# A change to a kernel

A Trainium2 kernel in Tile for eight cores. Each change is traced through the code before it is run; then its result is given, and at the end why.

## The inputs

From the reference program:

~~~python
kernel_name = 'mk_seq_postln_d1_jaxref_r4_46268c'
~~~

The reference program's inputs, by name, type and shape, before any split over the cores:

~~~text
L0_attn_x: bfloat16 [1, 4096, 256]
L0_attn_W_attn: bfloat16 [256, 768]
L0_attn_b_attn: bfloat16 [768]
L0_attn_W_proj: bfloat16 [256, 256]
L0_attn_b_proj: bfloat16 [256]
L0_ffn_w1_w: bfloat16 [1024, 256]
L0_ffn_w1_s: bfloat16 [1024]
L0_ffn_w2_w: bfloat16 [1024, 256]
L0_ffn_w2_s: bfloat16 [1024]
L0_ffn_h1_w: bfloat16 [1024, 1024]
L0_ffn_h1_s: bfloat16 [1024]
L0_ffn_h2_w: bfloat16 [1024, 1024]
L0_ffn_h2_s: bfloat16 [1024]
L0_ffn_w3_w: bfloat16 [256, 1024]
L0_ffn_w3_s: bfloat16 [256]
~~~

## The kernel

This version passes the check below. Lines that stand in the diff are not repeated here, as marked.

~~~python
import ml_dtypes
import numpy as np
import concourse.bass as bass
import concourse.tile as tile
from concourse import mybir
BF = mybir.dt.bfloat16
F32 = mybir.dt.float32
ACT = mybir.ActivationFunctionType
ALU = mybir.AluOpType
T, C, H, D, HID = 4096, 256, 16, 16, 1024
NR = 8
# ... lines 12 to 88 stand in the diff
        tc.tile_pool(name="small", bufs=4) as small,
        tc.tile_pool(name="pp", bufs=3) as ppool,
        tc.tile_pool(name="sps", bufs=3, space=bass.MemoryType.PSUM) as sps,
        tc.tile_pool(name="accps", bufs=1, space=bass.MemoryType.PSUM) as accps,
# ... lines 93 to 109 stand in the diff
        QT = per.tile([128, 4, 512], BF, name="QT")
        V = per.tile([128, 32, 16, 18], BF, name="V")
        yT = per.tile([128, 4, 512], BF, name="yT")
        z32 = per.tile([128, 4, 256], F32, name="z32")
        zT = per.tile([128, 2, 512], BF, name="zT")
        w1T = per.tile([128, 2, HID], BF, name="w1T")
        w2T = per.tile([128, 2, HID], BF, name="w2T")
# ... lines 117 to 272 stand in the diff
            ve = small.tile([128, 1], F32, name="ve")
            rstd = small.tile([128, 1], F32, name="rstd")
            nc.vector.bn_stats(st[:], r)
            nc.vector.bn_aggr(mv[:], st[:])
            nc.vector.tensor_scalar(out=ve[:], in0=mv[:, 1:2], scalar1=1e-5, scalar2=None, op0=ALU.add)
            nc.gpsimd.tensor_tensor(out=rstd[:], in0=ve[:], in1=mhalf[:], op=ALU.pow)
            return mv, rstd
        def u_proj(c):
            def f():
                ps = genps.tile([128, 256], F32, name="psk", tag="gen")
                for g in range(4):
                    nc.tensor.matmul(
                        ps[:], lhsT=yT[:, g, 128 * c : 128 * c + 128], rhs=wp[:, g, :], start=(g == 0), stop=(g == 3)
                    )
                r = rot.tile([128, 256], F32, name="r1", tag="r1")
                nc.vector.tensor_tensor(out=r[:], in0=ps[:], in1=xown[:, c, :], op=ALU.add)
                mv, rstd = layernorm_stats(r[:])
                nc.vector.tensor_scalar(
                    out=z32[:, c, :], in0=r[:], scalar1=mv[:, 0:1], scalar2=rstd[:, 0:1], op0=ALU.subtract, op1=ALU.mult
                )
# ... lines 293 to 299 stand in the diff
                ps = genps.tile([128, 2, 128], BF, name="psx", tag="gen")
# ... lines 301 to 307 stand in the diff
            g2 = rot.tile([128, 8, 384], BF, name="g2", tag="fb", bufs=2)
            pre = rot.tile([128, 8, 384], F32, name="pre", tag="wn_h", bufs=1)
            units = []
            def ua(o):
                def f():
                    ps = sps.tile([128, 2, 512], F32, name="sc", tag="sc")
                    for q, w in ((0, w1T), (1, w2T)):
                        for k in range(2):
                            nc.tensor.matmul(
                                ps[:, q, 0:n], lhsT=w[:, k, 128 * o : 128 * o + 128], rhs=zT[:, k, t0 : t0 + n],
# ... lines 318 to 342 stand in the diff
                        for k in range(8):
                            nc.tensor.matmul(
# ... lines 345 to 352 stand in the diff
                    lo = 128 * c - t0
                    for k in range(8):
                        nc.tensor.matmul(ps[:], lhsT=g2[:, k, lo : lo + 128], rhs=w3T[:, k, :], start=(k == 0), stop=(k == 7))
                    r = rot.tile([128, 256], F32, name="r1", tag="r1")
                    nc.vector.tensor_tensor(out=r[:], in0=ps[:], in1=z32[:, c, :], op=ALU.add)
                    mv, rstd = layernorm_stats(r[:])
# ... lines 359 to 380 stand in the diff
            for g in range(4):
                ts = _tiles(c, g)
                for i, t in enumerate(ts):
                    seq.append((c, g, t, i == 0, i == len(ts) - 1))
        pt = {}
        accs = {}
# ... lines 387 to 421 stand in the diff
                    )
                    started.add(h)
            if last:
                ysb = rot.tile([128, 128], F32, name="ysb", tag="ysb")
                nc.vector.tensor_copy(ysb[:], acc[:, 128 * g : 128 * g + 128])
                den = rot.tile([128, 128], F32, name="den", tag="den")
                nc.vector.stream_shuffle(den[:], ysb[:], [16] * 32)
                rec = rot.tile([128, 128], F32, name="rec", tag="rec")
                nc.vector.reciprocal(rec[:], den[:])
                nc.vector.tensor_tensor(out=yT[:, g, 128 * c : 128 * c + 128], in0=ysb[:], in1=rec[:], op=ALU.mult)
                if g == 3:
                    bg[:0] = [u_proj(c), u_zT(c)]
        started = set()
        acc = accps.tile([128, 512], F32, name="acc")
# ... lines 436 to 476 stand in the diff
            j = 0
            while j < n:
                for q in (j + 1, j + 2):
# ... lines 480 to 486 stand in the diff
                for q in (j, j + 1):
                    if q < n:
                        pv(q)
                        if seq[q][4] and seq[q][1] == 3 and seq[q][0] == 2:
# ... lines 491 to 506 stand in the diff
                every[:], res[:].rearrange("p b c -> p (b c)"), remote_sem=recv, repeat="R p f -> S p R f"
            )
            cc.wait_inc(recv, 16, acquire=[every[:]])
        ov = out.rearrange("o (b u r) c -> u (o b) r c", b=4, u=128, r=8)
        ev = every[:].rearrange("p r (b c) -> p b r c", b=4)
        for b in range(4):
            (nc.sync if b % 2 else nc.scalar).dma_start(out=ov[:, b], in_=ev[:, b])
~~~

## The check

Each version is built for the chip and then run in the instruction-level simulator with its race detector on. The run must end, and the outputs must be finite and agree with the reference within bounds. A version can fail by a data race, a semaphore race, a deadlock, NaN or inf, wrong values, a read of memory that it has not written, or a refusal by the build. The simulator fills memory that was never written with NaN and refuses most reads of bytes that still belong to an earlier tile. Tile gives a tile its slot at its first write; tiles of one tag take their slots in the order in which the code first writes them, while other ready work may be reordered; a deadlock over slots is found when the kernel is built.

## Change 1, to the kernel above

~~~diff
--- before.py
+++ after.py
@@ -12,77 +12,90 @@
 NEG = -30000.0
 def input_shard_spec() -> dict[str, tuple]:
     return {}
-def _np_bf(a):
-    return np.asarray(a, dtype=np.float32).astype(ml_dtypes.bfloat16)
 def _consts():
-    ident = np.eye(128)
-    onehot = np.zeros((128, 16))
-    for s in range(4):
-        onehot[32 * s + np.arange(16), np.arange(16)] = 1
-    mask = np.zeros((NR, 128, 128))
-    p = np.arange(128)
+    mask = np.zeros((NR, 128, 16))
+    p = np.arange(128)[:, None]
     for r in range(NR):
-        for s in range(4):
-            for w in range(16):
-                mask[r, 32 * s + w, :] = np.where(p > 8 * w + r, NEG, 0.0)
+        mask[r] = np.where(p > 8 * np.arange(16)[None, :] + r, 0.0, 1.0)
     j = np.arange(512)
-    posk = np.stack([(j >> 4) << 4, j & 15, np.ones(512)])
-    posq = np.zeros((NR, 3, 512))
-    u = np.arange(512)
-    for r in range(NR):
-        i = 8 * u + r
-        posq[r] = np.stack([(i >> 4) << 4, i & 15, np.ones(512)])
-    ek = np.zeros((3, 8, 4, 128))
-    eq = np.zeros((3, 4, 128))
+    i0 = 8 * np.arange(512)
+    augk = np.zeros((128, 4, 512))
+    augq = np.zeros((128, 4, 512))
+    kc = np.zeros((128, 8, 4))
+    qc = np.zeros((NR, 128, 4))
     for g in range(4):
         for s in range(4):
             slope = 2.0 ** -(4 * g + s + 1)
             b = 32 * s + 16
-            ek[0, :, g, b] = slope
-            ek[2, :, g, b] = slope * 512 * np.arange(8)
-            ek[1, :, g, b + 1] = slope
-            ek[2, :, g, b + 2] = 1
-            ek[2, :, g, b + 3] = 1
-            eq[2, g, b] = 4
-            eq[2, g, b + 1] = 4
-            eq[0, g, b + 2] = -4 * slope
-            eq[1, g, b + 3] = -4 * slope
-    return dict(ident=ident, onehot=onehot, mask=mask, posk=posk, posq=posq, ek=ek, eq=eq)
-def _segments(c, h):
-    segs = []
-    for t in range(8):
-        segs.append((8 * c + t, 16 * t, 128, True))
-    full = [(kb, 0, 128, False) for kb in range(8 * c)]
-    return full + segs
-def _banks(c, h):
+            augk[b, g] = slope * ((j >> 4) << 4)
+            kc[b, :, g] = slope * 512 * np.arange(8)
+            augk[b + 1, g] = slope * (j & 15)
+            augk[b + 2 : b + 4, g] = 1
+            augq[b : b + 2, g] = 1
+            augq[b + 2, g] = -slope * ((i0 >> 4) << 4)
+            augq[b + 3, g] = -slope * (i0 & 15)
+            qc[:, b + 3, g] = -slope * np.arange(NR)
+    f32 = dict(kc=kc.astype(np.float32), qc=qc.astype(np.float32))
+    bf = dict(ident=np.eye(128), mask=mask, augk=augk, augq=augq)
+    bf = {k: np.asarray(v, dtype=np.float32).astype(ml_dtypes.bfloat16) for k, v in bf.items()}
+    return bf | f32
+WIN = [None] * 16
+def _head_banks(c, h):
+    w = WIN[h]
+    items = []
+    for kb in range(8 * c + 8):
+        a = max(0, 16 * (kb - 8 * c))
+        b = 128 if w is None else min(128, 16 * (kb - 8 * c) + 16 + w // 8)
+        if b > a:
+            items.append((kb, a, b))
+    wide = [x for x in items if x[0] < 8 * c]
+    diag = {kb - 8 * c: (kb, a, b) for kb, a, b in items if kb >= 8 * c}
+    order = (0, 1, 7, 2, 6, 3, 5, 4) if w is None else range(8)
     banks, cur, n = [], [], 0
-    for kb, a, b, diag in _segments(c, h):
-        while a < b:
-            if n == 512:
-                banks.append((h, cur, n))
-                cur, n = [], 0
-            w = min(b - a, 512 - n)
-            cur.append((kb, a, a + w, diag, n))
-            n += w
-            a += w
-            diag = False
-    if n:
-        banks.append((h, cur, n))
-    return banks
+    for kb, a, b in wide + [diag[t] for t in order]:
+        if n + b - a > 512:
+            banks.append((h, cur, n))
+            cur, n = [], 0
+        cur.append((kb, a, b, n))
+        n += b - a
+    banks.append((h, cur, n))
+    return [(h, segs, n, [o for kb, a, b, o in segs if kb >= 8 * c]) for h, segs, n in banks]
+def _runs(offs):
+    offs = sorted(offs)
+    runs = []
+    while offs:
+        best = [offs[0]]
+        for o in offs[1:]:
+            st = o - offs[0]
+            r = [offs[0]]
+            while r[-1] + st in offs:
+                r.append(r[-1] + st)
+            if len(r) > len(best):
+                best = r
+        runs.append((best[0], best[1] - best[0] if len(best) > 1 else 16, len(best)))
+        offs = [o for o in offs if o not in best]
+    return runs
 def _tiles(c, g):
-    per = [_banks(c, 4 * g + s) for s in range(4)]
+    per = [_head_banks(c, 4 * g + s) for s in range(4)]
     order = []
     for k in range(max(map(len, per))):
         for s in range(4):
             if k < len(per[s]):
                 order.append(per[s][k])
-    order.sort(key=lambda b: b[2] != 512)
+    order.sort(key=lambda b: -b[2])
     return [order[i : i + 2] for i in range(0, len(order), 2)]
 def kernel(tc: tile.TileContext, ins: dict, outs: list) -> None:
     nc = tc.nc
+    def bass_strided(p, bi, nb, o, st, ct):
+        if o + st * ct <= 512:
+            v = p[:, bi : bi + nb, o : o + st * ct]
+            return v.rearrange("p b (k s) -> p b k s", s=st)[:, :, :, 0:16]
+        lo = 512 - st * ct
+        v = p[:, bi : bi + nb, lo:512]
+        return v.rearrange("p b (k s) -> p b k s", s=st)[:, :, :, o - lo : o - lo + 16]
     x = ins["L0_attn_x"]
     out = outs[0]
-    cst = {k: nc.inline_tensor(_np_bf(v), name="cst_" + k) for k, v in _consts().items()}
+    cst = {k: nc.inline_tensor(v, name="cst_" + k) for k, v in _consts().items()}
     with (
         tc.tile_pool(name="per", bufs=1) as per,
         tc.tile_pool(name="rot", bufs=2) as rot,
@@ -93,17 +106,20 @@
         tc.tile_pool(name="genps", bufs=1, space=bass.MemoryType.PSUM) as genps,
     ):
         ident = per.tile([128, 128], BF, name="ident")
-        onehot = per.tile([128, 16], BF, name="onehot")
-        mask = per.tile([128, 128], BF, name="mask")
-        posk = per.tile([128, 512], BF, name="posk")
-        posq = per.tile([128, 512], BF, name="posq")
-        ek = per.tile([128, 8, 4, 128], BF, name="ek")
-        eq = per.tile([128, 4, 128], BF, name="eq")
+        mask = per.tile([128, 16], BF, name="mask")
+        augk = per.tile([128, 4, 512], BF, name="augk")
+        augq = per.tile([128, 4, 512], BF, name="augq")
+        kct = per.tile([128, 8, 4], F32, name="kct")
+        qct = per.tile([128, 4], F32, name="qct")
+        kc = per.tile([128, 8, 4], F32, name="kc")
+        qc = per.tile([128, 4], F32, name="qc")
+        bcol = per.tile([128, 12], BF, name="bcol")
+        bprow = per.tile([1, 256], BF, name="bprow")
+        cprow = per.tile([1, 256], BF, name="cprow")
         wa = per.tile([128, 2, 768], BF, name="wa")
         wq = per.tile([128, 2, 16, 32], BF, name="wq")
         wk = per.tile([128, 2, 16, 32], BF, name="wk")
         wp = per.tile([128, 4, 256], BF, name="wp")
-        bvb = per.tile([128, 256], BF, name="bvb")
         xown = per.tile([128, 4, 256], BF, name="xown")
         xownT = per.tile([128, 2, 512], BF, name="xownT")
         KT = per.tile([128, 4, T], BF, name="KT")
@@ -117,156 +133,133 @@
         h1T = per.tile([128, 8, HID], BF, name="h1T")
         h2T = per.tile([128, 8, HID], BF, name="h2T")
         w3T = per.tile([128, 8, C], BF, name="w3T")
+        ws = per.tile([128, 4, 8], BF, name="ws")
+        wsf = per.tile([128, 3, 8], F32, name="wsf")
+        s3b = per.tile([128, 256], BF, name="s3b")
         res = per.tile([128, 4, 256], BF, name="res")
-        eps = per.tile([128, 1], F32, name="eps")
         mhalf = per.tile([128, 1], F32, name="mhalf")
         pid = nc.sync.partition_id()
-        xnat = []
-        for ch in range(4):
-            xn = rot.tile([128, 8, 256], BF, name="xn", tag="xn")
-            xnat.append(xn)
+        xs = x.rearrange("o t c -> (o t) c")
+        xTs = {}
+        def load_xT(sc):
+            xTs[sc] = rot.tile([128, 2, 512], BF, name="xT", tag="xT", bufs=8)
+            nc.sync.dma_start_transpose(out=xTs[sc][:], in_=xs[512 * sc : 512 * sc + 512, :])
         wattn = ins["L0_attn_W_attn"]
-        def load_x(ch, eng, halves=2):
-            xv = x.rearrange("o (k p) c -> p (o k) c", p=128)
-            hw = 8 // halves
-            for q in range(halves):
-                eng.dma_start(
-                    out=xnat[ch][:, q * hw : q * hw + hw, :],
-                    in_=xv[:, 8 * ch + q * hw : 8 * ch + q * hw + hw, :],
-                )
-        load_x(0, nc.sync)
+        battn = ins["L0_attn_b_attn"]
         nc.scalar.dma_start(out=wa[:], in_=wattn.rearrange("(k p) n -> p k n", p=128))
-        nc.scalar.dma_start(out=ident[:], in_=cst["ident"][:, :])
+        load_xT(0)
         xr = x.rearrange("o (b u r) c -> (o r) u b c", b=4, u=128, r=8)
         nc.sync.dma_start(out=xown[:], in_=xr[bass.ds(pid, 1)].rearrange("o u b c -> (o u) b c"))
-        nc.gpsimd.memset(posk[:], 0.0)
-        nc.gpsimd.memset(posq[:], 0.0)
-        nc.vector.memset(ek[:], 0.0)
-        nc.gpsimd.memset(eq[:], 0.0)
+        nc.scalar.dma_start(out=augk[:, 0:2], in_=cst["augk"][:, 0:2, :])
+        load_xT(1)
+        nc.scalar.dma_start(out=kct[:], in_=cst["kc"][:, :, :])
+        nc.scalar.dma_start(out=augq[:], in_=cst["augq"][:, :, :])
+        nc.sync.dma_start(out=qct[:], in_=cst["qc"][bass.ds(pid, 1)].rearrange("o p c -> (o p) c"))
+        nc.sync.dma_start(out=mask[:], in_=cst["mask"][bass.ds(pid, 1)].rearrange("o p c -> (o p) c"))
+        nc.scalar.dma_start(out=augk[:, 2:4], in_=cst["augk"][:, 2:4, :])
+        nc.scalar.dma_start(out=ident[:], in_=cst["ident"][:, :])
+        nc.vector.memset(wk[:], 0.0)
         nc.vector.memset(wq[:], 0.0)
-        nc.vector.memset(wk[:], 0.0)
+        nc.vector.memset(bcol[:], 0.0)
+        bview = battn.rearrange("(t g s d) -> s d (t g)", t=3, g=4, s=4)
+        for s in range(4):
+            nc.gpsimd.dma_start(out=bcol[32 * s : 32 * s + 16, :], in_=bview[s])
+        nc.gpsimd.memset(V[:, :, :, 16:17], 1.0)
         nc.gpsimd.memset(wp[:], 0.0)
-        nc.vector.memset(eps[:], 1e-5)
         nc.vector.memset(mhalf[:], -0.5)
-        nc.scalar.dma_start(out=posk[0:3, :], in_=cst["posk"][:, :])
-        nc.scalar.dma_start(out=ek[0:3], in_=cst["ek"][:, :, :, :])
-        nc.scalar.dma_start(out=eq[0:3], in_=cst["eq"][:, :, :])
-        nc.sync.dma_start(out=posq[0:3, :], in_=cst["posq"][bass.ds(pid, 1)].rearrange("o p c -> (o p) c"))
-        nc.sync.dma_start(out=mask[:], in_=cst["mask"][bass.ds(pid, 1)].rearrange("o p c -> (o p) c"))
-        nc.scalar.dma_start(out=onehot[:], in_=cst["onehot"][:, :])
-        battn = ins["L0_attn_b_attn"]
-        nc.gpsimd.dma_start(
-            out=eq[2:3].rearrange("o g (s d) -> o (g s) d", s=4)[:, :, 0:16],
-            in_=battn[0:256].rearrange("(o h d) -> o h d", o=1, d=16),
-        )
+        wav = wa[:].rearrange("p k (t h d) -> p k t h d", t=3, d=16)
+        for k in range(2):
+            nc.vector.tensor_copy(wk[:, k, :, 0:16], wav[:, k, 1])
+        for k in range(2):
+            nc.vector.tensor_scalar(out=wq[:, k, :, 0:16], in0=wav[:, k, 0], scalar1=0.25, scalar2=None, op0=ALU.mult)
         for sc in range(8):
-            nc.gpsimd.dma_start(
-                out=ek[2:3, sc].rearrange("o g (s d) -> o (g s) d", s=4)[:, :, 0:16],
-                in_=battn[256:512].rearrange("(o h d) -> o h d", o=1, d=16),
-            )
-        nc.gpsimd.dma_start(out=bvb[:], in_=battn[512:768].rearrange("(o n) -> o n", o=1).partition_broadcast(128) if False else battn[512:768].rearrange("(o n) -> o n", o=1).to_broadcast([128, 256]))
+            nc.vector.tensor_tensor(out=kc[:, sc, :], in0=kct[:, sc, :], in1=bcol[:, 4:8], op=ALU.add)
+        nc.vector.scalar_tensor_tensor(out=qc[:], in0=bcol[:, 0:4], scalar=0.25, in1=qct[:], op0=ALU.mult, op1=ALU.add)
         wproj = ins["L0_attn_W_proj"].rearrange("(g s d) n -> s d g n", g=4, s=4)
         for s in range(4):
             nc.gpsimd.dma_start(out=wp[32 * s : 32 * s + 16], in_=wproj[s])
-        nc.gpsimd.dma_start(out=wp[16:17, 0, :], in_=ins["L0_attn_b_proj"].rearrange("(o n) -> o n", o=1))
-        for ch in range(4):
-            nc.gpsimd.memset(V[:, 8 * ch : 8 * ch + 8], 0.0)
-            nc.gpsimd.memset(V[:, 8 * ch : 8 * ch + 8, :, 16:17], 1.0)
-        wav = wa[:].rearrange("p k (t h d) -> p k t h d", t=3, d=16)
-        for k in range(2):
-            nc.vector.tensor_copy(wk[:, k, :, 0:16], wav[:, k, 1])
-            nc.vector.tensor_copy(wq[:, k, :, 0:16], wav[:, k, 0])
-        wn = {}
-        for nm, key, nt, wd in (("w1", "w1", 8, 256), ("w2", "w2", 8, 256), ("h1", "h1", 8, 1024), ("h2", "h2", 8, 1024), ("w3", "w3", 2, 1024)):
-            wn[nm] = rot.tile([128, nt, wd], BF, name="wn_" + nm, tag="wn_h" if wd == 1024 and nt == 8 else "wn_s", bufs=1 if wd == 1024 and nt == 8 else 3)
-            wn[nm + "s"] = small.tile([128, nt], BF, name="ws_" + nm, tag="ws", bufs=5)
-            wn[nm + "f"] = small.tile([128, nt], F32, name="wf_" + nm, tag="wf", bufs=5)
-        def load_w(nm):
-            nc.sync.dma_start(out=wn[nm][:], in_=ins["L0_ffn_%s_w" % nm].rearrange("(t p) i -> p t i", p=128))
-            nc.sync.dma_start(out=wn[nm + "s"][:], in_=ins["L0_ffn_%s_s" % nm].rearrange("(t p) -> p t", p=128))
-        def scale_w(nm):
-            nt = 2 if nm == "w3" else 8
-            nc.vector.tensor_scalar(
-                out=wn[nm + "f"][:], in0=wn[nm + "s"][:], scalar1=0.5 if nm == "w2" else 1.0, scalar2=None, op0=ALU.mult
-            )
-            for t in range(nt):
-                nc.gpsimd.tensor_scalar(
-                    out=wn[nm][:, t, :], in0=wn[nm][:, t, :], scalar1=wn[nm + "f"][:, t : t + 1], scalar2=1.0,
-                    op0=ALU.mult, op1=ALU.mult,
-                )
-        xTs = {}
-        def u_xT(sc):
+        nc.gpsimd.dma_start(out=bprow[:], in_=ins["L0_attn_b_proj"].rearrange("(o n) -> o n", o=1))
+        for q, nm in enumerate(("w1", "w2", "h1", "h2")):
+            nc.gpsimd.dma_start(out=ws[:, q, :], in_=ins["L0_ffn_%s_s" % nm].rearrange("(t p) -> p t", p=128))
+        nc.gpsimd.dma_start(
+            out=s3b[:], in_=ins["L0_ffn_w3_s"].rearrange("(o n) -> o n", o=1).to_broadcast([128, 256])
+        )
+        xownr = x.rearrange("o (q r) c -> (o r) q c", r=8)
+        nc.sync.dma_start_transpose(out=xownT[:], in_=xownr[bass.ds(pid, 1)].rearrange("o q c -> (o q) c"))
+        for sc in range(2, 8):
+            load_xT(sc)
+        for nm, dst in (("w1", w1T), ("w2", w2T), ("h1", h1T), ("h2", h2T), ("w3", w3T)):
+            wsrc = ins["L0_ffn_%s_w" % nm]
+            rows = wsrc.shape[0]
+            st = 512 if rows > 512 else rows
+            for q in range(0, rows, st):
+                nc.sync.dma_start_transpose(out=dst[:, :, q : q + st], in_=wsrc[q : q + st, :])
+        wkv = wk[:].rearrange("p k h d -> p k (h d)")
+        wqv = wq[:].rearrange("p k h d -> p k (h d)")
+        def u_K(sc, gp):
             def f():
-                ch, hf = divmod(sc, 2)
-                ps = genps.tile([128, 2, 512], BF, name="psx", tag="gen")
-                for k in range(2):
-                    for b in range(4):
-                        nc.tensor.transpose(
-                            ps[:, k, 128 * b : 128 * b + 128], xnat[ch][:, 4 * hf + b, 128 * k : 128 * k + 128], ident[:]
-                        )
-                xTs[sc] = rot.tile([128, 2, 512], BF, name="xT", tag="xT", bufs=2)
-                nc.vector.tensor_copy(xTs[sc][:], ps[:])
-            return f
-        def u_K(sc, g):
-            def f():
-                ps = genps.tile([128, 512], F32, name="psk", tag="gen")
-                wkv = wk[:].rearrange("p k h d -> p k (h d)")
-                for k in range(2):
-                    nc.tensor.matmul(
-                        ps[:], lhsT=wkv[:, k, 128 * g : 128 * g + 128], rhs=xTs[sc][:, k, :],
-                        start=(k == 0), stop=False,
-                    )
-                nc.tensor.matmul(ps[:], lhsT=ek[:, sc, g, :], rhs=posk[:], start=False, stop=True)
-                nc.vector.tensor_copy(KT[:, g, 512 * sc : 512 * sc + 512], ps[:])
-            return f
-        def u_V(kb2):
-            def f():
-                ps = genps.tile([128, 2, 256], F32, name="psv", tag="gen")
-                for b in range(2):
+                ps = sps.tile([128, 2, 512], F32, name="sc", tag="sc")
+                for q in range(2):
+                    g = 2 * gp + q
                     for k in range(2):
                         nc.tensor.matmul(
-                            ps[:, b, :], lhsT=xTs[kb2 // 4][:, k, 128 * ((kb2 + b) % 4) : 128 * ((kb2 + b) % 4) + 128], rhs=wa[:, k, 512:768],
+                            ps[:, q, :], lhsT=wkv[:, k, 128 * g : 128 * g + 128], rhs=xTs[sc][:, k, :],
                             start=(k == 0), stop=(k == 1),
                         )
-                for b in range(2):
-                    nc.vector.tensor_tensor(
-                        out=V[:, kb2 + b, :, 0:16], in0=ps[:, b].rearrange("p (h d) -> p h d", d=16),
-                        in1=bvb[:].rearrange("p (h d) -> p h d", d=16), op=ALU.add,
-                    )
-            return f
-        def u_xownT():
-            ps = genps.tile([128, 2, 512], BF, name="psx", tag="gen")
-            for k in range(2):
+                for q in range(2):
+                    g = 2 * gp + q
+                    nc.vector.scalar_tensor_tensor(
+                        out=KT[:, g, 512 * sc : 512 * sc + 512], in0=ps[:, q, :], scalar=kc[:, sc, g : g + 1],
+                        in1=augk[:, g, :], op0=ALU.add, op1=ALU.add,
+                    )
+            return 0.86, f
+        def u_V(sc, on_act=False):
+            def f():
+                ps = sps.tile([128, 4, 256], F32, name="scv", tag="sc")
                 for b in range(4):
-                    nc.tensor.transpose(ps[:, k, 128 * b : 128 * b + 128], xown[:, b, 128 * k : 128 * k + 128], ident[:])
-            nc.vector.tensor_copy(xownT[:], ps[:])
-        def u_Q(g):
+                    for k in range(2):
+                        nc.tensor.matmul(
+                            ps[:, b, :], lhsT=xTs[sc][:, k, 128 * b : 128 * b + 128], rhs=wa[:, k, 512:768],
+                            start=(k == 0), stop=(k == 1),
+                        )
+                dst = V[:, 4 * sc : 4 * sc + 4, :, 0:16]
+                src = ps[:].rearrange("p b (h d) -> p b h d", d=16)
+                if on_act:
+                    nc.scalar.copy(out=dst, in_=src)
+                else:
+                    nc.vector.tensor_copy(dst, src)
+            return 0.86, f
+        def u_Q(gp):
             def f():
-                ps = genps.tile([128, 512], F32, name="psk", tag="gen")
-                wqv = wq[:].rearrange("p k h d -> p k (h d)")
-                for k in range(2):
-                    nc.tensor.matmul(
-                        ps[:], lhsT=wqv[:, k, 128 * g : 128 * g + 128], rhs=xownT[:, k, :], start=(k == 0), stop=False
-                    )
-                nc.tensor.matmul(ps[:], lhsT=eq[:, g, :], rhs=posq[:], start=False, stop=True)
-                nc.vector.tensor_scalar(out=QT[:, g, :], in0=ps[:], scalar1=0.25, scalar2=None, op0=ALU.mult)
-            return f
-        def u_wT(nm, dst, it, o0):
-            def f():
-                nt = min(8, 2 if nm == "w3" else 8)
-                ps = genps.tile([128, 8, 128], BF, name="psx", tag="gen")
-                if nm == "w3":
-                    for a in range(4):
-                        for o in range(2):
-                            nc.tensor.transpose(
-                                ps[:, 2 * a + o, :], wn[nm][:, o, 128 * (it + a) : 128 * (it + a) + 128], ident[:]
-                            )
-                    nc.vector.tensor_copy(dst[:, it : it + 4, :].rearrange("p a c -> p (a c)"), ps[:].rearrange("p a c -> p (a c)"))
-                else:
-                    for o in range(8):
-                        nc.tensor.transpose(ps[:, o, :], wn[nm][:, o, 128 * it : 128 * it + 128], ident[:])
-                    nc.vector.tensor_copy(dst[:, it, :], ps[:].rearrange("p a c -> p (a c)"))
-            return f
+                ps = sps.tile([128, 2, 512], F32, name="sc", tag="sc")
+                for q in range(2):
+                    g = 2 * gp + q
+                    for k in range(2):
+                        nc.tensor.matmul(
+                            ps[:, q, :], lhsT=wqv[:, k, 128 * g : 128 * g + 128], rhs=xownT[:, k, :],
+                            start=(k == 0), stop=(k == 1),
+                        )
+                for q in range(2):
+                    g = 2 * gp + q
+                    nc.vector.scalar_tensor_tensor(
+                        out=QT[:, g, :], in0=ps[:, q, :], scalar=qc[:, g : g + 1], in1=augq[:, g, :],
+                        op0=ALU.add, op1=ALU.add,
+                    )
+            return 0.86, f
+        def u_consts():
+            ps = genps.tile([128, 256], F32, name="psk", tag="gen")
+            for g in range(4):
+                nc.tensor.matmul(ps[0:1, :], lhsT=bcol[:, 8 + g : 9 + g], rhs=wp[:, g, :], start=(g == 0), stop=(g == 3))
+            nc.vector.tensor_tensor(out=cprow[:], in0=ps[0:1, :], in1=bprow[:], op=ALU.add)
+            nc.gpsimd.dma_start(out=wp[16:17, 0, :], in_=cprow[:])
+            nc.vector.tensor_scalar(out=s1h[:], in0=ws[:, 0, :], scalar1=0.5, scalar2=None, op0=ALU.mult)
+            nc.vector.scalar_tensor_tensor(
+                out=wsf[:, 0, :], in0=ws[:, 0, :], scalar=0.5, in1=ws[:, 1, :], op0=ALU.mult, op1=ALU.mult
+            )
+            nc.vector.tensor_copy(wsf[:, 1:3, :], ws[:, 2:4, :])
+            for k in range(8):
+                nc.vector.tensor_tensor(out=w3T[:, k, :], in0=w3T[:, k, :], in1=s3b[:], op=ALU.mult)
+        s1h = per.tile([128, 8], F32, name="s1h")
         def layernorm_stats(r):
             st = small.tile([128, 6], F32, name="st")
             mv = small.tile([128, 2], F32, name="mv")
@@ -293,7 +286,7 @@
                 zb = rot.tile([128, 256], BF, name="zb", tag="zb")
                 nc.vector.tensor_copy(zb[:], z32[:, c, :])
                 zbs[c] = zb
-            return f
+            return 0.45, f
         zbs = {}
         def u_zT(c):
             def f():
@@ -301,7 +294,7 @@
                 for k in range(2):
                     nc.tensor.transpose(ps[:, k, :], zbs[c][:, 128 * k : 128 * k + 128], ident[:])
                 nc.vector.tensor_copy(zT[:, :, 128 * c : 128 * c + 128], ps[:])
-            return f
+            return 0.2, f
         def ffn_units(t0, n, tailmode):
             hb = rot.tile([128, 8, 384], BF, name="hb", tag="fb", bufs=2)
             g1 = rot.tile([128, 8, 384], BF, name="g1", tag="fb", bufs=2)
@@ -318,25 +311,30 @@
                                 start=(k == 0), stop=(k == 1),
                             )
                     th = rot.tile([128, 384], F32, name="th", tag="th")
-                    nc.scalar.activation(th[:, :n], ps[:, 0, 0:n], ACT.Tanh, scale=0.5)
+                    nc.scalar.activation(th[:, :n], ps[:, 0, 0:n], ACT.Tanh, scale=s1h[:, o : o + 1])
                     a = rot.tile([128, 384], F32, name="a", tag="a")
                     nc.vector.scalar_tensor_tensor(
                         out=a[:, :n], in0=th[:, :n], scalar=1.0, in1=ps[:, 0, 0:n], op0=ALU.add, op1=ALU.mult
                     )
-                    nc.vector.tensor_tensor(out=hb[:, o, :n], in0=a[:, :n], in1=ps[:, 1, 0:n], op=ALU.mult)
-                return f
-            def ub(w, src, dst, o):
+                    nc.vector.scalar_tensor_tensor(
+                        out=hb[:, o, :n], in0=a[:, :n], scalar=wsf[:, 0, o : o + 1], in1=ps[:, 1, 0:n],
+                        op0=ALU.mult, op1=ALU.mult,
+                    )
+                return 4 * n / 2400.0 + 0.02, f
+            def ub(li, w, src, dst, o):
                 def f():
                     ps = genps.tile([128, 512], F32, name="psk", tag="gen")
                     for k in range(8):
                         nc.tensor.matmul(
                             ps[:, 0:n], lhsT=w[:, k, 128 * o : 128 * o + 128], rhs=src[:, k, :n], start=(k == 0), stop=(k == 7)
                         )
-                    nc.vector.tensor_copy(pre[:, o, :n], ps[:, 0:n])
+                    nc.vector.tensor_scalar(
+                        out=pre[:, o, :n], in0=ps[:, 0:n], scalar1=wsf[:, li, o : o + 1], scalar2=None, op0=ALU.mult
+                    )
                     if o == 7:
                         nc.scalar.activation(dst[:, :, :n], pre[:, :, :n], ACT.Gelu)
-                return f
-            def ub_tail(w, src, dst, o4):
+                return 8 * n / 2400.0 + 0.04, f
+            def ub_tail(li, w, src, dst, o4):
                 def f():
                     ps = sps.tile([128, 4, 128], F32, name="sct", tag="sc")
                     for o in range(4):
@@ -345,8 +343,11 @@
                                 ps[:, o, :], lhsT=w[:, k, 128 * (o4 + o) : 128 * (o4 + o) + 128], rhs=src[:, k, :n],
                                 start=(k == 0), stop=(k == 7),
                             )
-                    nc.scalar.activation(dst[:, o4 : o4 + 4, :n], ps[:], ACT.Gelu)
-                return f
+                    for o in range(4):
+                        nc.scalar.activation(
+                            dst[:, o4 + o, :n], ps[:, o, :], ACT.Gelu, scale=wsf[:, li, o4 + o : o4 + o + 1]
+                        )
+                return 1.8, f
             def uc(c):
                 def f():
                     ps = genps.tile([128, 256], F32, name="psk", tag="gen")
@@ -359,22 +360,20 @@
                     nc.vector.tensor_scalar(
                         out=res[:, c, :], in0=r[:], scalar1=mv[:, 0:1], scalar2=rstd[:, 0:1], op0=ALU.subtract, op1=ALU.mult
                     )
-                return f
+                return 0.9, f
             units += [ua(o) for o in range(8)]
             if tailmode:
-                units += [ub_tail(h1T, hb, g1, o) for o in (0, 4)]
-                units += [ub_tail(h2T, g1, g2, o) for o in (0, 4)]
+                units += [ub_tail(1, h1T, hb, g1, o) for o in (0, 4)]
+                units += [ub_tail(2, h2T, g1, g2, o) for o in (0, 4)]
             else:
-                units += [ub(h1T, hb, g1, o) for o in range(8)]
-                units += [ub(h2T, g1, g2, o) for o in range(8)]
+                units += [ub(1, h1T, hb, g1, o) for o in range(8)]
+                units += [ub(2, h2T, g1, g2, o) for o in range(8)]
             units += [uc(c) for c in range(t0 // 128, (t0 + n) // 128)]
             return units
         def kv_units(ch):
             us = []
             for sc in (2 * ch, 2 * ch + 1):
-                us.append(u_xT(sc))
-                us += [u_K(sc, g) for g in range(4)]
-                us += [u_V(4 * sc), u_V(4 * sc + 2)]
+                us += [u_K(sc, 0), u_K(sc, 1), u_V(sc)]
             return us
         seq = []
         for c in range(4):
@@ -387,35 +386,46 @@
         def qk(i):
             c, g, banks, _, _ = seq[i]
             ps = sps.tile([128, 2, 512], F32, name="sc", tag="sc")
-            for bi, (h, segs, n) in enumerate(banks):
+            for bi, (h, segs, n, _) in enumerate(banks):
                 s = 32 * (h % 4)
-                for kb, a, b, diag, off in segs:
+                for kb, a, b, off in segs:
                     nc.tensor.matmul(
                         ps[:, bi, off : off + b - a], lhsT=KT[s : s + 32, g, 128 * kb : 128 * kb + 128],
-                        rhs=QT[s : s + 32, g, 128 * c + a : 128 * c + b], start=True, stop=not diag, tile_position=(s, 0),
+                        rhs=QT[s : s + 32, g, 128 * c + a : 128 * c + b], start=True, stop=True, tile_position=(s, 0),
                         skip_group_check=True,
                     )
-                    if diag:
-                        nc.tensor.matmul(
-                            ps[:, bi, off : off + 16], lhsT=mask[s : s + 32, :], rhs=onehot[s : s + 32, :],
-                            start=False, stop=True, tile_position=(s, 0), skip_group_check=True,
-                        )
             p = ppool.tile([128, 2, 512], BF, name="p", tag="p")
-            n0, n1 = banks[0][2], banks[1][2]
+            n0 = banks[0][2]
+            n1 = banks[1][2] if len(banks) > 1 else 0
             if n0 == n1:
                 nc.scalar.activation(p[:, :, 0:n0], ps[:, :, 0:n0], ACT.Exp)
+            elif n0 == 512 and n1:
+                pf, sf = p[:].rearrange("p b n -> p (b n)"), ps[:].rearrange("p b n -> p (b n)")
+                nc.scalar.activation(pf[:, 0 : n0 + n1], sf[:, 0 : n0 + n1], ACT.Exp)
             else:
                 nc.scalar.activation(p[:, 0, 0:n0], ps[:, 0, 0:n0], ACT.Exp)
-                nc.scalar.activation(p[:, 1, 0:n1], ps[:, 1, 0:n1], ACT.Exp)
+                if n1:
+                    nc.scalar.activation(p[:, 1, 0:n1], ps[:, 1, 0:n1], ACT.Exp)
+            same = len(banks) > 1 and banks[0][3] == banks[1][3]
+            for bi in (0,) if same else range(len(banks)):
+                nb = 2 if same else 1
+                for o, st, ct in _runs(banks[bi][3]):
+                    m = mask[:].unsqueeze(1).unsqueeze(1).to_broadcast([128, nb, ct, 16])
+                    pv_ = p[:, bi : bi + nb, o : o + 16] if ct == 1 else None
+                    if ct == 1:
+                        pv_ = p[:, bi : bi + nb, o : o + 16].unsqueeze(2)
+                    else:
+                        pv_ = bass_strided(p, bi, nb, o, st, ct)
+                    nc.gpsimd.tensor_tensor(out=pv_, in0=pv_, in1=m, op=ALU.mult)
             pt[i] = p
         def pv(i):
             c, g, banks, first, last = seq[i]
             if first:
                 started.clear()
             p = pt.pop(i)
-            for bi, (h, segs, n) in enumerate(banks):
+            for bi, (h, segs, n, _) in enumerate(banks):
                 s = 32 * (h % 4)
-                for kb, a, b, diag, off in segs:
+                for kb, a, b, off in segs:
                     nc.tensor.matmul(
                         acc[s : s + 17, 128 * g + a : 128 * g + b], lhsT=V[:, kb, h, 0:17], rhs=p[:, bi, off : off + b - a],
                         start=h not in started, stop=True, tile_position=(0, s), skip_group_check=True,
@@ -436,41 +446,16 @@
         nc.vector.memset(acc[:], 0.0)
         bg = []
         with tc.manual_schedule(engines={mybir.EngineType.PE, mybir.EngineType.Activation}):
-            for u in kv_units(0)[:7]:
-                u()
-            u_xownT()
-            for g in range(4):
-                u_Q(g)()
-            for u in kv_units(0)[7:]:
-                u()
-            load_x(1, nc.sync)
-            for nm in ("w1", "w2", "h1"):
-                load_w(nm)
-            load_x(2, nc.sync)
+            k00, k01, v0, k10, k11, v1 = kv_units(0)
+            for u in (k00, k10, u_Q(0)):
+                u[1]()
+            bg += [u_V(0, True), u_V(1, True), k01, k11, u_Q(1)]
             n = len(seq)
-            nt_chunk = {c: [i for i in range(n) if seq[i][0] == c] for c in range(4)}
-            wt = {1: [], 2: []}
-            for nm, dst in (("w1", w1T), ("w2", w2T)):
-                wt[1] += [u_wT(nm, dst, it, 0) for it in range(2)]
-            wt[1] += [u_wT("h1", h1T, it, 0) for it in range(8)]
-            wt[2] += [u_wT("h2", h2T, it, 0) for it in range(8)]
-            wt[2] += [u_wT("w3", w3T, it, 0) for it in (0, 4)]
             def start_chunk(c):
                 if c < 3:
                     bg.extend(kv_units(c + 1))
-                if c == 0:
-                    pass
                 if c == 1:
-                    for nm in ("w1", "w2", "h1"):
-                        scale_w(nm)
-                    load_x(3, nc.sync)
-                    load_w("h2")
-                    load_w("w3")
-                    bg.extend(wt[1])
-                if c == 2:
-                    scale_w("h2")
-                    scale_w("w3")
-                    bg.extend(wt[2])
+                    bg.append((0.3, u_consts))
             qk(0)
             cur_chunk = 0
             start_chunk(0)
@@ -480,7 +465,7 @@
                     if q < n:
                         if seq[q][0] != cur_chunk:
                             while bg:
-                                bg.pop(0)()
+                                bg.pop(0)[1]()
                             cur_chunk = seq[q][0]
                             start_chunk(cur_chunk)
                         qk(q)
@@ -491,16 +476,17 @@
                             bg.extend(ffn_units(0, 384, False))
                 left = len([i for i in range(j + 2, n) if seq[i][0] == cur_chunk])
                 steps = max(1, (left + 1) // 2)
-                k = -(-len(bg) // steps)
-                for _ in range(k):
-                    if bg:
-                        bg.pop(0)()
+                budget = max(0.5, sum(u[0] for u in bg) / steps)
+                while bg and budget > 0.2:
+                    cst_, f = bg.pop(0)
+                    budget -= cst_
+                    f()
                 j += 2
             while bg:
-                bg.pop(0)()
+                bg.pop(0)[1]()
             for u in ffn_units(384, 128, True):
-                u()
-        every = rot.tile([128, 8, 1024], BF, name="every", tag="wn_h", bufs=1)
+                u[1]()
+        every = rot.tile([128, 8, 1024], BF, name="every", tag="every", bufs=1)
         with tc.collective(replica_groups=[list(range(8))], shared_outs=[every[:]], sems=1) as cc:
             (recv,) = cc.sems
             cc.remote_dma_broadcast_einops(
~~~

### Trace

1. Hunks in order.
 - Host constants: `ident/onehot/mask/posk/posq/ek/eq` become `mask [NR,128,16]`, `augk`, `augq`, `kc`, `qc`.
 - Banks and runs: `_head_banks` packs whole segments into banks, and `_runs` groups diagonal offsets.
 - Tiles: new `augk`, `augq`, `kct/kc`, `qct/qc`, `bcol`, `bprow`, `cprow`, `ws`, `wsf`, `s3b`, `s1h`.
 - Loads: `xT` (tag "xT", bufs 8), `xownT` and the FFN weights arrive by `dma_start_transpose` on sync. The zero memset of `V` goes, and only `V[:, :, :, 16:17]` is set to 1.
 - `u_K`, `u_V`, `u_Q` move to tag "sc" in PSUM. `u_consts` is new.
 - FFN: the `w1`, `w2`, `h1` and `h2` scales are applied at evacuation.
 - `qk`: the mask becomes a Pool multiply on `p`.
 - Driver: K and Q for g 0,1 run first. V and the rest go to `bg`, drained by a cost budget.
 - `every` gets its own tag.

2. Space. Bytes per partition in `per`:
 - constants and small tiles up to `cprow`: 9856
 - `wa`, `wq`, `wk`, `wp`, `xown`, `xownT`: 13312
 - `KT`: 32768
 - `QT`: 4096
 - `V`: 18432
 - `yT`, `z32`, `zT`: 10240
 - `w1T`, `w2T`, `h1T`, `h2T`, `w3T`: 45056
 - the rest: 2784

 Together these are 136544.
 `rot` holds xT 16384, fb 12288, pre 12288, th and a 6144, r1 2048, zb 1024, ysb/den/rec 3072 and every 16384, which is 69632.
 `small` is 512 with 32-byte padding, and `pp` is 6144.
 The total is 212832 against about 208 KiB. It fits, with next to no margin. The Trainium skill's SBUF page gives about 208 KiB usable.

3. PSUM. "sc" is 3 slots of 2 banks, and `scv [128,4,256]` F32 is also 4096 bytes, so 2 banks. With `acc` 1 and "gen" 1 the sum is 8 banks. Each `u_V` block b writes 1 KiB, so two blocks share a bank. The second block's start clears the bits of the first, but the first group has already finished, and data is not cleared. This closes.

4. Do `qk` operands exist at trip 0? `k00`, `k10` and `u_Q(0)` run before `qk(0)`. They write `KT[:, 0:2, 0:1024]` and `QT[:, 0:2]`. Chunk 0 needs kb 0..7, which is 1024 columns. `kc` is written from `kct` and `bcol`, and `qc` from `bcol` and `qct`, all issued before those units. `bcol` is zeroed before its four row DMAs, so every row is defined. `wk` and `wq` are zeroed before the head copies. This closes.

5. Bank lists for c=0. The widths are 128,112,16,96,32,80,48 = 512, then 64. Each head has banks of 512 and 64, so g has eight banks and four tiles. Chunk 0 is therefore seq 0..15, with g=2 starting at 8. Diagonal offsets lie inside the written columns. Are PSUM columns past `n` read? For 64/64 the Exp takes `ps[:, :, 0:64]`, all written. The flat read `0 : n0 + n1` runs only when n0 is 512. This closes.

6. `bass_strided`. When `o + st*ct > 512`, `lo = 512 - st*ct`, and the slice takes `o - lo` to `o - lo + 16` in each stride. The last run element ends inside 512, so `o - lo + 16 <= st`. The Pool multiply touches SBUF `p` and `mask` only, so Pool's ban from PSUM is respected.

7. Who writes `V` before the first `pv`? `pv` reads `lhsT=V[:, kb, h, 0:17]`. Writers of columns 0:16 are only `u_V`: `dst = V[:, 4 * sc : 4 * sc + 4, :, 0:16]`. The removed lines `nc.gpsimd.memset(V[:, 8 * ch : 8 * ch + 8], 0.0)` used to define every column. The remaining memset covers column 16 alone.

8. Order of the driver, by hand. `bg += [u_V(0, True), u_V(1, True), k01, k11, u_Q(1)]` only queues closures. Next come `qk(0)`, `cur_chunk = 0` and `start_chunk(0)`, which queues six more. No line between these and `j = 0` pops `bg`.
 Trip j=0: q=1 and q=2 are in chunk 0 (seq runs to 15), so the `while bg` drain is not entered; `qk(1)` and `qk(2)` run. Then `for q in (j, j + 1)` calls `pv(0)` and `pv(1)`. Only afterwards does the budget loop run: 11 units at 0.86 sum to 9.46, `left` is 14, `steps` 7, budget 1.35, so two units pop. These are `u_V(0)` and `u_V(1)`.

9. Can the scheduler lift `u_V` ahead? Dependencies follow the code's order: `pv(0)` comes before the V writes, so the later write waits on the read. PE and Activation are also under `manual_schedule`, and both the `u_V` matmuls and its `nc.scalar.copy` sit on those engines. No schedule gives `pv(0)` the V data. In the passing version both full `kv_units(0)` halves, V included, ran before `qk(0)`.

10. Effect. `pv(0)` takes weights whose columns 0:16 were never written, filled with NaN. The products enter `acc` rows `s : s + 16`; later `start=False` matmuls only add, so NaN stays through `ysb`, `yT` and `u_proj`. It is not a matter of stale values from another tile: `per` has bufs 1 and `V` owns its slot.

11. Remaining places. `k01`, `k11` pop at j=2. At j=4, 7 units remain, 6.02/5 = 1.2, so `u_Q(1)` and one more pop, before `qk(8)` at j=6. That order holds. `u_consts` reads `wp` row 16 of g 0 against a zero `bcol` row, then the DMA writes it; `u_proj` for c=0 was queued earlier, and its drain at the last `pv` of chunk 0 could take that row before `b_proj` is placed. `start_chunk(1)` runs at `qk(16)` in trip j=14, before `pv(15)` inserts `u_proj(0)` at the front of `bg`. So `u_proj(0)` precedes `u_consts`, and chunk 0 lacks its projected bias: a second, finite fault, met later.

12. Weighing. The V read in trip 0 is certain on every schedule and is met first. It is a read of bytes never written. Since the simulator fills those with NaN and V's tile itself is allocated by the column-16 memset, it should show as NaN rather than as a refusal over another tile's bytes. The bias order ranks below. The forecast is failure with NaN, and the neighbouring class is the unwritten read itself.

Verdict before the run: it produces NaN or inf (chance of passing: 4 in 100).

### Result

The version read memory that it had not written, or went out of bounds.

~~~text
concourse.bass_interp.WorkerFailure: Worker process crashed during simulation: 1 (exit code 1), 2 (exit code 1), 3 (exit code 1), 4 (exit code 1), 5 (exit code 1), 6 (exit code 1), 7 (exit code 1), 8 (exit code 1)
Worker 1 raised RuntimeError: Attempt to read data for sbuf tensor V_134 (id: 25) accessed memory that's partially uninitialized
(The other workers' errors are in this exception's `raised`, and on stderr.)
~~~

## Trying a fix

Steps 7, 8 and 10 found this: worker 1's `V_134` is `V`, read by `pv(0)` while both `u_V` units wait in `bg`. They must run before the loop; after `qk(0)` keeps scores first. Step 11's late `u_consts` is mended too: `u_proj(0)` needs its bias row.

~~~diff
--- before.py
+++ after.py
@@ -450,12 +450,14 @@
             for u in (k00, k10, u_Q(0)):
                 u[1]()
-            bg += [u_V(0, True), u_V(1, True), k01, k11, u_Q(1)]
+            bg += [k01, k11, u_Q(1)]
             n = len(seq)
             def start_chunk(c):
                 if c < 3:
                     bg.extend(kv_units(c + 1))
-                if c == 1:
+                if c == 0:
                     bg.append((0.3, u_consts))
             qk(0)
+            for u in (u_V(0, True), u_V(1, True)):
+                u[1]()
             cur_chunk = 0
             start_chunk(0)
~~~

Both `V` blocks of chunk 0 are written before `pv(0)`; later ones are drained before their chunk. The queue starts at 8.04 over 7 steps, so `k01` and `k11` pop at j=0 and `u_Q(1)` at j=2, before `qk(8)`. `u_consts` is drained before `pv(15)` inserts `u_proj(0)`. The risks are a hidden fault in the new transposed loads or the collective, and values out of bounds. A pass is likely. Chance of passing: 84 in 100.

The patched version passed the check.

The run confirms that the patched version passes on all eight cores; it was not run on a chip. The patch cures the fault: both `u_V` units now precede `pv(0)`. It gives up their deferral past `qk(1)`, `qk(2)`, `pv(0)` and `pv(1)`; the other queued units stay in `bg`. The hunk that queues `u_consts` at chunk 0 was not tested alone, so no run shows that the missing bias would have failed the check.

## Why change 1 failed

Tile derives dependencies from the order in which the code issues instructions, so a closure waiting in `bg` writes nothing that an earlier-issued `pv` can read. In the kernel before, both halves of `kv_units(0)` ran before `qk(0)`, and the whole of V was zeroed as well. The message names V but no instruction; the reader is likely the first matmul of `pv(0)`. A chip would multiply whatever bytes SBUF held, so its results would be harmed too (not run).

The trace in hindsight. Cause and place were right, the form of failure was not. Steps 7 to 9 decided it: the writers of columns 0:16 that chunk 0 needs were still queued when `pv(0)` and `pv(1)` were issued. Step 12 is false in "it should show as NaN rather than as a refusal": the simulator refused the read. The spread of NaN through `acc` in step 10 was therefore never reached. Step 11 is false in "`u_proj` for c=0 was queued earlier": `u_consts` is queued at `qk(16)`, and `pv(15)` then inserts `u_proj(0)` ahead of it. Its conclusion, a missing projected bias in chunk 0, still follows from the code; that was not run. The patched version does not have it, since `u_consts` is queued at chunk 0 and drained before `qk(16)`. Step 1's list of new constants leaves out `ident`, which stays. The recounted sums, 212832 bytes and 8 banks, hold.

To carry over. When a change moves producers into a deferred work queue, run the driver by hand and check that each producer is popped before its first consumer is issued. A whole-tile memset does not replace that order: with it the early consumer would read zeros in place of the data.
